# A change to a kernel

A Trainium2 kernel in raw Bass. Each change is traced through the code before it is run; then its result is given, and at the end why.

## The inputs

From the reference program:

~~~python
kernel_name = 'mk_gnn_resnorm_d1_gnn_r8_fbd0d4'
_drawn_inputs = setup_inputs
def setup_inputs(seed: int=0):
    np.random.seed(seed)
    _w = jnp.asarray
    def _rec_inputs():
        import jax
        import jax.numpy as jnp
        _gk = jax.random.key(seed)
        x = -0.0002117 + 1 * jax.random.normal(jax.random.fold_in(_gk, 1), (1250, 1024), jnp.float32)
        src = jax.random.randint(jax.random.fold_in(_gk, 2), (40000,), 0, 1250, jnp.int32)
        dst = jnp.minimum((1250 * jax.random.uniform(jax.random.fold_in(_gk, 3), (40000,)) ** 2.0).astype(jnp.int32), 9999)
        _o = jnp.argsort(dst, stable=True)
        src = src[_o]
        dst = dst[_o]
        return (x, src, dst)
    x, src, dst = _rec_inputs()
    def _L0_gnn_setup():
        import jax, jax.numpy as jnp
        import numpy as np
        N_NODES = 3125
        N_EDGES = 50000
        D = 1024
        def _sage_layer(h, edge_src, edge_dst, deg_inv, W_self, W_neigh, b):
            msg = h[edge_src]
            agg = jax.ops.segment_sum(msg, edge_dst, num_segments=h.shape[0])
            mean = agg * deg_inv[:, None]
            return h @ W_self + mean @ W_neigh + b
        key = jax.random.key(seed)
        ks = jax.random.split(key, 8)
        s = 1.0 / np.sqrt(D)
        return {'x': jax.random.normal(ks[0], (N_NODES, D), dtype=jnp.float32), 'edge_src': jax.random.randint(ks[1], (N_EDGES,), 0, N_NODES, dtype=jnp.int32), 'edge_dst': jax.random.randint(ks[2], (N_EDGES,), 0, N_NODES, dtype=jnp.int32), 'W_self0': jax.random.normal(ks[3], (D, D), dtype=jnp.float32) * s, 'W_neigh0': jax.random.normal(ks[4], (D, D), dtype=jnp.float32) * s, 'b0': jnp.zeros((D,), dtype=jnp.float32), 'W_self1': jax.random.normal(ks[5], (D, D), dtype=jnp.float32) * s, 'W_neigh1': jax.random.normal(ks[6], (D, D), dtype=jnp.float32) * s, 'b1': jnp.zeros((D,), dtype=jnp.float32)}
    _L0_gnn_all = _L0_gnn_setup()
    _L0_gnn_in = {k: v for k, v in _L0_gnn_all.items() if k in ('W_self0', 'W_neigh0', 'b0', 'W_self1', 'W_neigh1', 'b1')}
    del _L0_gnn_all
    return {'x': x, 'src': src, 'dst': dst, 'L0_gnn_W_self0': _L0_gnn_in['W_self0'], 'L0_gnn_W_neigh0': _L0_gnn_in['W_neigh0'], 'L0_gnn_b0': _L0_gnn_in['b0'], 'L0_gnn_W_self1': _L0_gnn_in['W_self1'], 'L0_gnn_W_neigh1': _L0_gnn_in['W_neigh1'], 'L0_gnn_b1': _L0_gnn_in['b1']}
def setup_inputs(seed=0):
    import zlib
    import numpy as np
    out = dict(_drawn_inputs(seed))
    spreads = {'L0_gnn_b0': (0.0, 0.1), 'L0_gnn_b1': (0.0, 0.1)}
    factors = {}
    for name, (base, spread) in spreads.items():
        noise = np.random.default_rng([zlib.crc32(name.encode()), seed]).standard_normal(out[name].shape)
        drawn = base * np.exp(spread * noise) if base else spread * noise
        out[name] = jnp.asarray(drawn.astype(out[name].dtype))
    for name, factor in factors.items():
        out[name] = (out[name] * factor).astype(out[name].dtype)
    return out
~~~

## The kernel

This version passes the check below. Parts that the changes do not touch are left out, as marked.

~~~python
from contextlib import ExitStack
import concourse.bass as bass
from concourse import mybir
ALU = mybir.AluOpType
ACT = mybir.ActivationFunctionType
AX = mybir.AxisListType
F32 = mybir.dt.float32
F16 = mybir.dt.float16
BF16 = mybir.dt.bfloat16
I32 = mybir.dt.int32
U16 = mybir.dt.uint16
RMAX = bass.bass_isa.ReduceOp.max
P = 128
WIN = 24
CK = 2
GR = 2
RING = 4
HOT = 8
LOT = 8
def gnn_kernel(nc, x, src, dst, Wn0, Ws0, b0, Wn1, Ws1, b1, out):
    N, D = x.shape
    E = src.shape[0]
    TP = 128
    EP = 125
    JT = -(-N // TP)
    NP = JT * TP
    LAST = N - (JT - 1) * TP
    KT = D // P
    HD = D // 2
    GE = CK * EP
    NG = E // GE
    NWIN = -(-N // WIN)
    NPAD = NP
    HN = JT * WIN
    assert TP == P and NWIN * WIN <= NPAD and D == P * KT and E == GE * NG and HD <= 512 and HN <= 512
    CH = [420, 420, N - 840]
    CO = [0, 420, 840]
    CD = [420, 420, NP - 840]
    DEG = (6, 7, 2)
    SELF = (4, 5, 3)
    BLK = JT * P
    RE = GR * GE
    NR = NG // GR
    GT = 8
    EARLY = 2
    FRONT = 7
    IT = JT // 2
    KEPT = KT - 1
    FIRST = GT * JT
    MORE = 3 * GT
    assert FIRST + GT + (KEPT - 1) // 2 * MORE == NG
    SAME = 7
    assert GT == KT == HOT == LOT and NR * RE == E
    def groups_of(t):
        if isinstance(t, int) and t == 0:
            return 0, 0
        return GT * t - GT, 2 * GT if isinstance(t, int) and t == JT - 1 else GT
    def at(s0, g, n):
        return (s0 + g if isinstance(s0, int) else g) % n
    assert groups_of(JT - 1)[0] + groups_of(JT - 1)[1] == FIRST
    with ExitStack() as ctx:
        def sb(name, shape, dt):
            return ctx.enter_context(nc.sbuf_tensor(name, shape, dt))
        def sem(name):
            return ctx.enter_context(nc.semaphore(name))
        xz = sb("xz", [P, 2 * JT * D], F16)
        zh = sb("zh", [P, KT + 1, 2, BLK], F16)
        wn = sb("wn", [P, KT + 1, 2, D], F16)
        ws = sb("ws", [P, KT + 1, 2, D], F16)
        A = sb("A", [P, JT, NPAD], U16)
# ... lines 71 to 77 left out
        ident = sb("ident", [P, P], F32)
        ones = sb("ones", [P, P], F32)
# ... lines 80 to 83 left out
        mx = sb("mx", [P, 5 * KT + 16], F32)
        hmx = sb("hmx", [P, 3 * KT], F32)
        S = sb("S", [P, 64], F32)
        nwin_i = sb("nwin_i", [1, 2], I32)
        SG = sb("SG", [P, 2, GR], F32)
# ... lines 89 to 92 left out
        ps = ctx.enter_context(nc.psum_tensor("ps", [P, 8, 512], F32))
# ... lines 94 to 99 left out
        AF = A[:].bitcast(F16)
        A32 = A[:].bitcast(I32)
        QH = HOT * CK * HN
# ... lines 103 to 116 left out
        b1bc = wnf[0:TP, 0, :]
        xres = [wnf[0:TP, 1 + i, :] for i in range(2)]
        ybuf = [wnf[0:TP, 3 + i, :] for i in range(2)]
        obuf = [wnf[0:TP, 5 + i, :] for i in range(2)]
        def raw(w, k, n=1):
            return w[:, k + 1:k + 1 + n].rearrange("p k h d -> p k (h d)").bitcast(F32)
        rounded = scratch[0:TP, 0:NPAD]
        left = scratch[0:TP, NPAD:2 * NPAD]
        rest = nc.dram_tensor("rest", [TP, JT, NPAD], F16).ap()
        slices = lohot[0:TP].rearrange("p s c n -> p (s c n)")[:, 0:2 * CD[2]].rearrange("p (i n) -> p i n", i=2)
        def bank(b, n=2):
            return ps[:, b:b + n, :].rearrange("p b c -> p (b c)")
        col = {}
        def c(name, rows=P):
            i = col.setdefault(name, len(col))
            assert i < 64, name
            return S[0:rows, i:i + 1]
# ... lines 134 to 138 left out
        w_in = {n: sem(f"{n}_in") for n in ("ws0", "wn1", "ws1")}
# ... lines 140 to 142 left out
        A_zeroed = sem("A_zeroed")
# ... lines 144 to 152 left out
        counts_ready = sem("counts_ready")
        counts_copied = sem("counts_copied")
        counts_added = sem("counts_added")
        self_summed = sem("self_summed")
        self_kept = sem("self_kept")
        gram_ready = sem("gram_ready")
        cs_ready = sem("cs_ready")
        passed = sem("passed")
        sums_done = sem("sums_done")
        win_step = sem("win_step")
        max_done = sem("max_done")
        maxes_ready = sem("maxes_ready")
        max_spread = sem("max_spread")
        scale_ready = sem("scale_ready")
# ... lines 167 to 196 left out
        rest_step = sem("rest_step")
        rest_stored = sem("rest_stored")
        rest_in = [sem(f"rest_in{i}") for i in range(2)]
        rest_used = sem("rest_used")
        block = ctx.enter_context(nc.Block())
        WN = {"wn0": (wn, ws, Wn0), "ws0": (ws, ws, Ws0), "wn1": (ws, ws, Wn1), "ws1": (wn, wn, Ws1)}
        ORDER = ["x", "wn0", "b0", "ws0", "wn1", "h", "ws1"]
        SPLIT = ["wn0", "ws0", "wn1", "ws1"]
        MC = {"x": 0} | {n: JT + KT * m for m, n in enumerate(SPLIT)}
        def load_weights(eng, name):
            _, buf, dram = WN[name]
            d = dram.rearrange("(k p) d -> p k d", p=P)
            for k in range(0, KT, 2):
                landed = wn0_in[k // 2] if name == "wn0" else w_in[name]
                eng.dma_start(raw(buf, k, 2), d[:, k:k + 2, :]).then_inc(landed, 16)
        def low_part(eng, name, k):
            n = SPLIT.index(name)
            eng.wait_ge(w_high, n * KT + k + 1)
            w, wr, _ = WN[name]
            eng.scalar_tensor_tensor(w[:, bass.ds(k, 1), 1, :].rearrange("p k d -> p (k d)"),
                                     wr[:, bass.ds(k + 1, 1)].rearrange("p k h d -> p (k h d)").bitcast(F32),
                                     c("s_" + name),
                                     w[:, bass.ds(k, 1), 0, :].rearrange("p k d -> p (k d)"),
                                     ALU.mult, ALU.subtract).then_inc(w_low, 1)
        UNITS, TILES = 3, 3 + 3 * KT
        def load_slices(eng, turn, start, width):
            for j in range(JT):
                if not (isinstance(turn, int) and turn == 0 and j < 2):
                    eng.wait_ge(rest_used, JT * turn + j - 1)
                eng.dma_start(slices[:, j % 2, 0:width], rest[:, j, bass.ds(start, width)]).then_inc(rest_in[j % 2], 16)
        def slice_in(eng, turn, j):
            eng.wait_ge(rest_in[j % 2], 16 * (turn * (JT // 2) + j // 2 + 1))
            return slices[:, j % 2]
        def turned(j):
            return 6 if j == JT - 1 else 2 * (j % 3)
        def apart(eng):
            eng.sem_inc(passed, 1)
# ... lines 234 to 264 left out
            def load_row(i, r, first=False):
                if not first:
                    sp.wait_ge(y_part, 2 * i + r - 1)
                rows = LAST if isinstance(i, int) and 2 * i + r == JT - 1 else TP
                sp.dma_start(xres[r][0:rows], x[bass.ds((2 * i + r) * TP, rows), :]).then_inc(x_again[r], 16)
            def store_row(i, r):
                for h in (1, 0):
                    half = slice(h * HD, (h + 1) * HD)
                    sp.wait_ge(o_ready[h], 2 * i + r + 1)
                    apart(sp)
                    rows = LAST if isinstance(i, int) and 2 * i + r == JT - 1 else TP
                    sp.dma_start(out[bass.ds((2 * i + r) * TP, rows), half], obuf[r][0:rows, half]).then_inc(o_stored[r], 16)
            def tile_slices(t):
                with sp.If(nwin > 1):
                    load_slices(sp, TILES + t, t * TP, TP)
# ... lines 280 to 297 left out
        def _(pool):
            own = [0]
            def link(ins):
                own[0] += 1
                ins.then_inc(pool_step, 1)
                pool.wait_ge(pool_step, own[0])
# ... lines 304 to 308 left out
            pool.iota(iota_lo[:], [[1, P]], base=0, channel_multiplier=0,
                      allow_small_or_imprecise_dtypes=True).then_inc(consts_ready, 1)
            pool.iota(iota_q[:], [[1, HN]], base=0, channel_multiplier=0,
                      allow_small_or_imprecise_dtypes=True).then_inc(consts_ready, 1)
            pool.memset(A32, 0).then_inc(A_zeroed, 1)
            pool.wait_ge(table_ready, 1)
            nwin = pool.value_load(nwin_i[0:1, 0:1], min_val=1, max_val=NWIN)
            def add(s, r, first, base):
                if not first:
                    pool.wait_ge(counts_added, s)
                pool.wait_ge(counts_copied, s + 1)
                apart(pool)
                a = A32[0:TP, :, bass.ds(base, WIN // 2)]
                pool.tensor_tensor(a, a, stage32[0:TP, r], ALU.add).then_inc(counts_added, 1)
            def adds(i):
                _, bases = nc.values_load_multi_w_load_instructions(
                    base_i[0:1, bass.ds(LOT * i, LOT)], engines=[pool.engine], min_val=0,
                    max_val=(NPAD - WIN) // 2, skip_runtime_bounds_check_because="clamped where it is computed")
                for r in range(LOT):
                    add(LOT * i + r, r % RING, isinstance(i, int) and i == 0 and r == 0, bases[r])
            def low_ws0(k, step):
                v = ws[:, bass.ds(k + 1, 1)].rearrange("p k h d -> p (k h d)").bitcast(F32)
                if step == 0:
                    pool.wait_ge(w_high, KT + k + 1)
                    pool.tensor_tensor(v, v, c("s_ws0").to_broadcast([P, 1, D]), ALU.mult).then_inc(ws0_scaled, 1)
                else:
                    pool.wait_ge(ws0_scaled, k + 1)
                    pool.tensor_tensor(ws[:, bass.ds(k, 1), 1, :].rearrange("p k d -> p (k d)"), v,
                                       ws[:, bass.ds(k, 1), 0, :].rearrange("p k d -> p (k d)"),
                                       ALU.subtract).then_inc(w_low, 1)
            def spread(n):
                pool.wait_ge(maxes_ready, n + 1)
                pool.partition_all_reduce(c("all" + ORDER[n]), c("max" + ORDER[n]), P, RMAX).then_inc(max_spread, 1)
            spread(0)
            spread(1)
            pool.wait_ge(A_zeroed, 1)
            spread(2)
            adds(0)
            adds(1)
            spread(3)
            adds(2)
            pool.wait_ge(scale_ready, 3)
            with pool.Fori(3, 6) as i:
                adds(i)
                for m in range(2):
                    low_ws0(i - 3, m)
            with pool.Fori(6, NG // LOT) as i:
                adds(i)
            with pool.If(nwin > 1):
                with pool.Fori(1, nwin) as w:
                    with pool.Fori(0, NG // RING) as i:
                        for r in range(RING):
                            add(w * NG + RING * i + r, r, False, w * (WIN // 2))
            spread(4)
            pool.wait_ge(unit_ready, 3 * (KT - 1))
            pool.memset(zh[:, 0:KT, :, N:NP], 0.0).then_inc(h_tail_zero, 1)
            spread(5)
            spread(6)
            pool.wait_ge(b1_in, 16)
            def residual(i):
                for r in range(2):
                    pool.wait_ge(x_again[r], 16 * (i + 1))
                    pool.tensor_tensor(xres[r], xres[r], b1bc, ALU.add).then_inc(xb_ready, 1)
            with pool.Fori(0, IT) as i:
                residual(i)
        @block.tensor
        def _(pe):
# ... lines 376 to 383 left out
            pe.matmul(ps[:, 5, 0:2 * NG], ones[0:NR, :], eb.rearrange("p a g h -> p (a g h)"), start=True,
                      stop=True).then_inc(edges_spread, 1)
            def count(s, r, slot, banks):
                pe.wait_ge(onehots_made, s + 1)
                if not (isinstance(s, int) and s < banks):
                    pe.wait_ge(counts_copied, s - banks + 1)
                for k in range(CK):
                    ins = pe.matmul(ps[0:TP, 8 - banks + r, 0:HN], lohot[0:EP, slot, k, :],
                                    qhot[0:EP, slot, k, :],
                                    start=(k == 0), stop=(k == CK - 1))
                ins.then_inc(counts_ready, 1)
            def gram(k):
                pe.wait_ge(wn0_in[k // 2], 16)
                for m in range(k, k + 2):
                    top = raw(ws, m).rearrange("p k d -> p (k d)").bitcast(BF16).rearrange(
                        "p (f c t) -> p f c t", f=KT, t=2)
                    for f in range(KT):
                        ins = pe.matmul(ps[:, 6, 0:P], top[:, f, :, 1], top[:, f, :, 1],
                                        start=(m == 0 and f == 0), stop=(m == KT - 1 and f == KT - 1))
                if k == KT - 2:
                    ins.then_inc(gram_ready, 1)
            for j in range(JT):
                pe.wait_ge(x_in[j], 16)
                if j == 2:
                    pe.wait_ge(table_ready, 1)
                if j == JT - 1:
                    pe.wait_ge(maxes_ready, 2)
                elif j >= 3:
                    pe.wait_ge(panel_out, j - 2)
                for k in range(KT):
                    b, o = divmod(k * P, 512)
                    ins = pe.transpose(ps[:, turned(j) + b, o:o + TP], xraw[0:TP, j, k * P:(k + 1) * P],
                                       ident[0:TP, 0:TP])
                ins.then_inc(panel_ready, 1)
                if 2 <= j < 2 + KT // 2:
                    gram(2 * j - 4)
            def panel(i, r, lhs, w, layer):
                t = 2 * i + r
                if layer == 0 and isinstance(t, int) and t < 2:
                    pe.wait_ge(panel_out, JT if t else FRONT)
                else:
                    pe.wait_ge(panel_out, (1 + layer) * JT + t - 1)
                if layer == 1 and isinstance(t, int) and t == 1:
                    pe.wait_ge(pre_ready, 3 * KT)
                s0, n = groups_of(t)
                for k in range(KT):
                    if layer == 0:
                        for g in range(k * n // KT, (k + 1) * n // KT):
                            count(s0 + g, at(s0, g, RING), at(s0, g, HOT), RING)
                        if isinstance(i, int) and t == 0:
                            pe.wait_ge(w_low, k + 1)
                    elif isinstance(i, int) and t == 0:
                        pe.wait_ge(h_low, 3 * (k + 1))
                        pe.wait_ge(w_low, 2 * KT + k + 1)
                    for a, bs in ((0, (0, 1)), (1, (0,))):
                        for b in bs:
                            for half in range(2):
                                ins = pe.matmul(ps[0:TP, 2 * r + half, :], lhs(a, k, t),
                                                w[:, k, b, half * HD:(half + 1) * HD],
                                                start=(k == 0 and a == 0 and b == 0),
                                                stop=(k == KT - 1 and a == 1))
                ins.then_inc(panel_ready, 1)
            def node_tiles(lhs, w, layer):
                for r in range(2):
                    panel(0, r, lhs, w, layer)
                with pe.Fori(1, IT - 1 + layer) as i:
                    for r in range(2):
                        panel(i, r, lhs, w, layer)
                if layer == 0:
                    for r in range(2):
                        panel(IT - 1, r, lhs, w, layer)
# ... lines 455 to 457 left out
            def self_part(f, n, b, counts, start, many):
                for k in range(KT):
                    for g in range(start + (KT * n + k) * many // (3 * KT), start + (KT * n + k + 1) * many // (3 * KT)):
                        count(counts + g, g % RING, g % HOT, RING)
                    if isinstance(f, int) and f == 1 and n == 0:
                        pe.wait_ge(w_low, KT + k + 1)
                    for a, h in ((0, 0), (0, 1), (1, 0)):
                        ins = pe.matmul(ps[:, b, 0:CH[n]], ws[:, k, a, bass.ds(f * P, P)],
                                        xT[h][:, k, CO[n]:CO[n] + CH[n]],
                                        start=(k == 0 and a == 0 and h == 0), stop=(k == KT - 1 and a == 1))
                ins.then_inc(self_summed, 1)
# ... lines 469 to 471 left out
                self_part(1, n, n, FIRST, 0, GT)
            with pe.Fori(1, KT // 2) as v:
                for u in range(2):
                    for n in range(3):
                        pe.wait_ge(self_kept, 6 * v + 3 * u + n - 5)
                        self_part(2 * v + u, n, n, v * MORE + (FIRST + GT - MORE), u * MORE // 2, MORE // 2)
            with pe.If(nwin > 1):
                with pe.Fori(1, nwin) as w:
                    with pe.Fori(0, NG // HOT) as i:
                        for r in range(HOT):
                            count(w * NG + HOT * i + r, r % RING, r, RING)
            pe.wait_ge(counts_copied, nwin * NG)
            for n in range(3):
                self_part(0, n, SELF[n], 0, 0, 0)
            def neighbour_part(f, n, with_rest):
                if not isinstance(f, int):
                    pe.wait_ge(pre_ready, 3 * f + n - 2)
                for j in range(JT):
                    z = [zflat[0:TP, bass.ds((2 * f + 2 + a) * BLK + j * P, P)] for a in range(2)]
                    if with_rest:
                        r = slice_in(pe, UNITS + 3 * f + n, j)
                        for a in range(2):
                            ins = pe.matmul(ps[:, n, 0:CH[n]], z[a], r[:, 0:CH[n]], start=(j == 0 and a == 0),
                                            stop=False)
                        ins.then_inc(rest_used, 1)
                    for a in range(2):
                        ins = pe.matmul(ps[:, n, 0:CH[n]], z[a], AF[0:TP, j, CO[n]:CO[n] + CH[n]],
                                        start=(j == 0 and a == 0 and not with_rest), stop=(j == JT - 1 and a == 1))
                ins.then_inc(unit_ready, 1)
            def neighbours(with_rest):
                for n in range(3):
                    if DEG[n] < 3:
                        pe.wait_ge(self_kept, 3 * KEPT)
                    for j in range(JT):
                        if with_rest:
# ... lines 507 to 565 left out
            def tiles(with_rest):
                tile(0, 0, True, with_rest)
                tile(0, 1, True, with_rest)
                with pe.Fori(1, IT) as i:
                    for r in range(2):
                        tile(i, r, False, with_rest)
# ... lines 572 to 576 left out
        def _(act):
            def take(s, r, banks):
                act.wait_ge(counts_ready, s + 1)
                if not (isinstance(s, int) and s < RING):
                    act.wait_ge(counts_added, s - RING + 1)
                act.activation(stage[0:TP, r], ps[0:TP, 8 - banks + r % banks, 0:HN].rearrange("p (j w) -> p j w", j=JT),
                               ACT.Copy).then_inc(counts_copied, 1)
            act.wait_ge(consts_ready, 2)
            for j in range(JT):
                act.wait_ge(x_in[j], 16)
                act.activation(unread[0:TP], xraw[0:TP, j, :], ACT.Abs,
                               accum_out=mx[0:TP, j:j + 1]).then_inc(sums_done, 1)
                act.wait_ge(sums_done, j + 1)
            def xhigh(j):
                act.wait_ge(panel_ready, j + 1)
                act.activation(xT[0][:, :, j * TP:(j + 1) * TP],
                               bank(turned(j)).rearrange("p (k n) -> p k n", n=P)[:, :, 0:TP],
                               ACT.Copy, scale=c("s_x")).then_inc(high_ready, 1)
            act.wait_ge(scale_ready, 1)
            for j in range(JT - 1):
                xhigh(j)
            def split(name, k):
                n = SPLIT.index(name)
                if name != "wn0":
                    act.wait_ge(w_low, n * KT + k)
                w, wr, _ = WN[name]
                act.activation(w[:, bass.ds(k, 1), 0, :].rearrange("p k d -> p (k d)"),
                               wr[:, bass.ds(k + 1, 1)].rearrange("p k h d -> p (k h d)").bitcast(F32),
                               ACT.Copy, scale=c("s_" + name)).then_inc(w_high, 1)
            def z0out(a, t):
                return zh[0:TP, 1:KT + 1, a, bass.ds(t * P, P)]
            def row_sums(k):
                act.wait_ge(w_in["ws0"], 16 * KT // 2)
                act.activation(wn[:, KT, 0, :], raw(ws, k).rearrange("p k d -> p (k d)"), ACT.Abs,
                               accum_out=mx[:, MC["ws0"] + k:MC["ws0"] + k + 1]).then_inc(sums_done, 1)
                act.wait_ge(sums_done, JT + k + 1)
            def panels(i, layer, splits=None, sums=False):
                for r in range(2):
                    t = 2 * i + r
                    s0, n = groups_of(t)
                    for g in range(n if layer == 0 else GT):
                        if layer == 0:
                            take(s0 + g, at(s0, g, RING), RING)
                        if splits == "ws0":
                            if isinstance(t, int) and t == JT - 1:
                                if g in (3, 4, 5):
                                    split(splits, KT - 6 + g)
                            elif g == 6:
                                split(splits, t - 4)
                        elif splits and g in (1, 5):
                            split(splits, 4 * i - 8 + 2 * r + g // 4)
                        if sums and g < (3 if r else 5):
                            row_sums(5 * r + g)
                    act.wait_ge(panel_ready, (1 + layer) * JT + t + 1)
                    p = bank(2 * r)[0:TP]
                    if layer == 0:
                        act.activation(z0out(0, t), p.rearrange("p (f c) -> p f c", f=KT), ACT.Copy,
                                       scale=2.0 ** -13).then_inc(high_ready, 1)
                    else:
                        act.activation(z1[0][:, bass.ds(t, 1), :].rearrange("p j d -> p (j d)"), p, ACT.Copy,
                                       scale=c("s_z1", TP)).then_inc(high_ready, 1)
            act.wait_ge(scale_ready, 2)
            for k in range(KT):
                split("wn0", k)
            xhigh(JT - 1)
            panels(0, 0)
            panels(1, 0, sums=True)
            act.wait_ge(scale_ready, 3)
            with act.Fori(2, 4) as i:
                panels(i, 0, "ws0")
            panels(4, 0, "ws0")
            act.wait_ge(cs_ready, 1)
            def keep(m, counts, start, many):
                for n in range(3):
                    for g in range(start + n * many // 3, start + (n + 1) * many // 3):
                        take(counts + g, g % RING, RING)
                    act.wait_ge(self_summed, 3 * m + n + 1)
                    act.activation(selfb[:, bass.ds(m * N + CO[n], CH[n])], ps[:, n, 0:CH[n]], ACT.Copy,
                                   scale=c("cs")).then_inc(self_kept, 1)
            keep(0, FIRST, 0, GT)
            with act.Fori(1, KT // 2) as v:
                for u in range(2):
                    keep(2 * v + u - 1, v * MORE + (FIRST + GT - MORE), u * MORE // 2, MORE // 2)
            act.wait_ge(table_ready, 1)
            nwin = act.value_load(nwin_i[0:1, 0:1], min_val=1, max_val=NWIN)
            with act.If(nwin > 1):
                with act.Fori(1, nwin) as w:
                    with act.Fori(0, NG // RING) as i:
                        for r in range(RING):
                            take(w * NG + RING * i + r, r, RING)
            def unit(f, n):
                v = 3 * f + n
                act.wait_ge(pre_ready, v + 1)
                apart(act)
                act.activation(h32[:, n, 0:CH[n]], pre[:, n, 0:CH[n]], ACT.Relu,
                               bias=b0h[:, bass.ds(f, 1)]).then_inc(h32_ready, 1)
                act.wait_ge(h32_ready, v + 1)
                act.activation(zflat[:, bass.ds(2 * f * BLK + CO[n], CH[n])], h32[:, n, 0:CH[n]],
                               ACT.Copy).then_inc(h_high, 1)
# ... lines 676 to 678 left out
            with act.Fori(3, 5) as f:
                for n in range(3):
                    unit(f, n)
            act.wait_ge(scale_ready, 4)
            with act.Fori(5, KT) as f:
                for n in range(3):
# ... lines 685 to 687 left out
            for k in range(2):
                split("wn1", KT - 2 + k)
            act.wait_ge(scale_ready, 5)
            with act.Fori(0, 2) as i:
                panels(i, 1)
            act.wait_ge(scale_ready, 6)
            with act.Fori(2, 4) as i:
                panels(i, 1, "ws1")
            panels(4, 1)
            def finish(i, r, first):
                t = 2 * i + r
                act.wait_ge(var_ready, t + 1)
                act.activation(ln[0:TP, r, 1:2], ln[0:TP, r, 0:1], ACT.Sqrt).then_inc(std_ready, 1)
                act.wait_ge(shift_ready, t + 1)
                if not first:
                    act.wait_ge(o_stored[r], 32 * i)
                act.activation(obuf[r][:, 0:HD], ybuf[r][:, 0:HD], ACT.Identity, bias=ln[0:TP, r, 3:4],
                               scale=ln[0:TP, r, 2:3]).then_inc(o_ready[0], 1)
# ... lines 706 to 711 left out
        def _(dve):
            own = [0]
            def link(ins):
                own[0] += 1
                ins.then_inc(dve_step, 1)
                dve.wait_ge(dve_step, own[0])
# ... lines 718 to 737 left out
            R = 1.5 * 2.0 ** 23
# ... lines 739 to 761 left out
            def find_q(step):
                bb = basebc[0:EP].rearrange("p (g h c) -> p h c g", h=GR, c=1).to_broadcast([EP, GR, CK, NR])
                qv = q[0:EP]
                step(dve.tensor_tensor(qv.rearrange("p (h c) g -> p h c g", h=GR),
                                       dv.rearrange("p (h c) g -> p h c g", h=GR), bb, ALU.subtract))
                step(dve.tensor_scalar(tmp, qv, 0.0, None, ALU.is_ge))
                step(dve.scalar_tensor_tensor(tmp, qv, float(WIN), tmp, ALU.is_lt, ALU.mult))
                step(dve.tensor_tensor(qv, qv, hiv, ALU.add))
                step(dve.tensor_tensor(qv, qv, tmp, ALU.mult))
                step(dve.tensor_scalar(qv, qv, -1.0, None, ALU.add))
            tmp = inside[0:EP]
            find_q(link)
            def onehots(s, r, row):
                if not (isinstance(s, int) and s < HOT):
                    dve.wait_ge(counts_ready, s - HOT + 1)
                for k in range(CK):
                    b = (r % GR) * CK + k
                    dve.tensor_scalar(lohot[0:EP, r, k, :], iota_lo[0:EP, :], lo[0:EP, b, bass.ds(row, 1)],
                                      None, ALU.is_equal)
                    ins = dve.tensor_scalar(qhot[0:EP, r, k, :], iota_q[0:EP, :], q[0:EP, b, bass.ds(row, 1)],
                                            None, ALU.is_equal)
                ins.then_inc(onehots_made, 1)
            def pow2(name, source):
                link(dve.tensor_scalar(c("t_" + name), source, 2.0 ** -40, None, ALU.max))
                link(dve.tensor_scalar(c("p_" + name).bitcast(I32), c("t_" + name).bitcast(I32), 0x7F800000, None,
                                       ALU.bitwise_and))
                link(dve.reciprocal(c("r_" + name), c("p_" + name)))
            def scale(name):
                n = ORDER.index(name)
                dve.wait_ge(max_spread, n + 1)
                pow2(name, c("all" + name))
                link(dve.tensor_scalar(c("s_" + name), c("r_" + name), 8192.0, None, ALU.mult))
            def signal(s):
                dve.sem_inc(s, 1)
            def tensor_max(name, n, cols):
                dve.tensor_reduce(c("max" + name), mx[:, cols:cols + n], AX.X, ALU.max).then_inc(maxes_ready, 1)
            def wmax(name, k):
                dve.wait_ge(w_in[name], 16 * KT // 2)
                dve.tensor_reduce(mx[:, bass.ds(MC[name] + k // 2, 1)],
                                  WN[name][1][:, bass.ds(k + 1, 2)].rearrange("p k h d -> p (k h d)").bitcast(F32),
                                  AX.X, ALU.max, apply_absolute_value=True).then_inc(max_done, 1)
            def xlow(j):
                dve.wait_ge(high_ready, j + 1)
                dve.scalar_tensor_tensor(xT[1][:, :, j * TP:(j + 1) * TP],
                                         bank(turned(j)).rearrange("p (k n) -> p k n", n=P)[:, :, 0:TP],
                                         c("s_x"), xT[0][:, :, j * TP:(j + 1) * TP],
                                         ALU.mult, ALU.subtract).then_inc(panel_out, 1)
            def ahead(s0, n):
                for s in range(s0, s0 + n):
                    onehots(s, s % HOT, s // GR)
            dve.wait_ge(sums_done, JT)
            tensor_max("x", JT, 0)
            ahead(0, EARLY)
            scale("x")
            signal(scale_ready)
            for j in range(FRONT - 1):
                xlow(j)
            dve.wait_ge(gram_ready, 1)
            squares = wn[:, KT].rearrange("p h d -> p (h d)").bitcast(F32)[:, 0:P]
            link(dve.tensor_tensor(squares, ps[:, 6, 0:P], ident[:], ALU.mult))
            dve.tensor_reduce(c("maxwn0"), squares, AX.X, ALU.max).then_inc(maxes_ready, 1)
            xlow(FRONT - 1)
            dve.wait_ge(max_spread, ORDER.index("wn0") + 1)
            root = c("t_wn0").bitcast(I32)
            link(dve.tensor_scalar(c("t_wn0"), c("allwn0"), 2.0 ** -80, None, ALU.max))
            link(dve.tensor_scalar(root, root, 23, None, ALU.logical_shift_right))
            link(dve.tensor_scalar(root, root, 127, None, ALU.add))
            link(dve.tensor_scalar(c("p_wn0").bitcast(I32), root, 1, 23, ALU.logical_shift_right,
                                   ALU.logical_shift_left))
# ... lines 831 to 838 left out
            dve.tensor_reduce(c("maxb0"), b0c[:], AX.X, ALU.max,
                              apply_absolute_value=True).then_inc(maxes_ready, 1)
            def low(t, r, layer):
                dve.wait_ge(high_ready, (1 + layer) * JT + t + 1)
                p = bank(2 * r)[0:TP]
                if layer == 0:
                    dve.scalar_tensor_tensor(zh[0:TP, 1:KT + 1, 1, bass.ds(t * P, P)],
                                             p.rearrange("p (f c) -> p f c", f=KT), 2.0 ** -13,
                                             zh[0:TP, 1:KT + 1, 0, bass.ds(t * P, P)],
                                             ALU.mult, ALU.subtract).then_inc(panel_out, 1)
                else:
                    dve.scalar_tensor_tensor(z1[1][:, bass.ds(t, 1), :].rearrange("p j d -> p (j d)"), p,
                                             c("s_z1", TP), z1[0][:, bass.ds(t, 1), :].rearrange("p j d -> p (j d)"),
                                             ALU.mult, ALU.subtract).then_inc(panel_out, 1)
            def nothing(i, m):
                pass
            def z_tile(i, r, extra=None):
                t = 2 * i + r
                s0, n = groups_of(t)
                for g in range(n):
                    if not (isinstance(t, int) and s0 + g < EARLY):
                        onehots(s0 + g, at(s0, g, HOT), (s0 + g) // GR if isinstance(s0, int) else
                                t * (GT // GR) + (g - GT) // GR)
                    if g == 6:
                        low(t - 1, 1 - r, 0)
                    if extra:
                        extra(g)
            def max_ws0(g):
                if g == 4:
                    dve.wait_ge(sums_done, JT + KT)
                    tensor_max("ws0", KT, MC["ws0"])
                if g == 7:
                    scale("ws0")
                    signal(scale_ready)
            def mul(o, a, b, f=1.0):
                link(dve.scalar_tensor_tensor(c(o), c(a), f, c(b), ALU.mult, ALU.mult))
# ... lines 875 to 880 left out
            mul("bound", "p_x", "pw", 4.0)
            dve.wait_ge(max_spread, ORDER.index("b0") + 1)
            link(dve.tensor_tensor(c("bound"), c("bound"), c("allb0"), ALU.add))
            pow2("h", c("bound"))
# ... lines 885 to 887 left out
            signal(cs_ready)
            mul("ca", "p_x", "p_wn0", 2.0 ** -13)
            mul("ca", "ca", "s_h")
            link(dve.reciprocal(c("r_ca"), c("ca")))
            link(dve.tensor_scalar(b0h[:], b0c[:], c("s_h"), None, ALU.mult))
            z_tile(JT // 2 - 1, 0, lambda g: low_part(dve, "ws0", {1: 3, 7: 4}[g]) if g in (1, 7) else None)
            z_tile(JT // 2 - 1, 1, lambda g: low_part(dve, "ws0", g - 5) if g in (10, 11, 12) else None)
            for g in range(GT):
                onehots(FIRST + g, g, (FIRST + g) // GR)
                if g == 3:
                    low(JT - 1, 1, 0)
            with dve.Fori(1, KT // 2) as v:
                for g in range(MORE):
                    onehots(v * MORE + (FIRST + GT - MORE + g), g % HOT,
                            v * (MORE // GR) + (FIRST + GT - MORE + g) // GR)
            def groups(i, extra):
                for r in range(2):
                    if not (isinstance(i, int) and i == 0 and r == 0):
                        low(2 * i + r - 1, 1 - r, 1)
                    for m in range(2):
                        extra(i, 2 * r + m)
            nwin = dve.value_load(nwin_i[0:1, 0:1], min_val=1, max_val=NWIN)
            with dve.If(nwin > 1):
                with dve.Fori(1, nwin) as w:
                    dve.wait_ge(onehots_made, w * NG)
                    n_step = [0]
                    def step(ins):
                        n_step[0] += 1
                        ins.then_inc(win_step, 1)
                        dve.wait_ge(win_step, (w - 1) * 7 + n_step[0])
# ... lines 918 to 920 left out
                    with dve.Fori(0, NG // HOT) as i:
                        for r in range(HOT):
                            onehots(w * NG + HOT * i + r, r, i * (HOT // GR) + r // GR)
            dve.wait_ge(counts_added, nwin * NG)
            apart(dve)
            with dve.If(nwin > 1):
# ... lines 927 to 939 left out
            def hlow(f, n):
                dve.wait_ge(h_high, 3 * f + n + 1)
                dve.tensor_tensor(zflat[:, bass.ds((2 * f + 1) * BLK + CO[n], CH[n])], h32[:, n, 0:CH[n]],
                                  zflat[:, bass.ds(2 * f * BLK + CO[n], CH[n])], ALU.subtract).then_inc(h_low, 1)
                dve.tensor_reduce(hmx[:, bass.ds(3 * f + n, 1)], h32[:, n, 0:CH[n]], AX.X,
                                  ALU.max).then_inc(hmax_done, 1)
            def unit(f, n):
                v = 3 * f + n
                dve.wait_ge(unit_ready, v + 1)
                dve.tensor_tensor(pre[:, n, 0:CH[n]], ps[:, n, 0:CH[n]], dinvbc[:, CO[n]:CO[n] + CH[n]],
                                  ALU.mult).then_inc(dsum, 1)
                dve.wait_ge(dsum, v + 1)
                if isinstance(f, int) and f == 0:
                    dve.scalar_tensor_tensor(pre[:, n, 0:CH[n]], ps[:, SELF[n], 0:CH[n]], c("cs"), pre[:, n, 0:CH[n]],
                                             ALU.mult, ALU.add).then_inc(pre_ready, 1)
                else:
                    dve.tensor_tensor(pre[:, n, 0:CH[n]], pre[:, n, 0:CH[n]],
                                      selfb[:, bass.ds((f - 1) * N + CO[n], CH[n])], ALU.add).then_inc(pre_ready, 1)
            def units(f, lows=False):
                for n in range(3):
                    if isinstance(f, int) and f == 0:
                        d = dinvbc[:, CO[n]:CO[n] + CD[n]]
                        link(dve.reciprocal(d, d))
                    unit(f, n)
                    if n:
                        hlow(f, n - 1)
                    elif not (isinstance(f, int) and f == 0):
                        hlow(f - 1, 2)
                    if lows and n:
                        low_part(dve, "wn1", 2 * f - 11 + n)
# ... lines 970 to 974 left out
            tensor_max("wn1", KT // 2, MC["wn1"])
# ... lines 976 to 997 left out
            groups(1, lambda i, m: wmax("ws1", 2 * m))
            dve.wait_ge(max_done, 2 * (KT // 2))
            tensor_max("ws1", KT // 2, MC["ws1"])
# ... lines 1001 to 1004 left out
                groups(i, lambda i, m: low_part(dve, "ws1", 4 * i - 8 + m))
# ... lines 1006 to 1049 left out
_INS = ["x", "src", "dst", "L0_gnn_W_neigh0", "L0_gnn_W_self0", "L0_gnn_b0", "L0_gnn_W_neigh1", "L0_gnn_W_self1",
        "L0_gnn_b1"]
def kernel(**inputs):
# ... lines 1053 to 1058 left out
    for name in _INS:
        a = _np.ascontiguousarray(inputs[name])
        arrays[f"in_{name}"] = a
        args.append(nc.dram_tensor(f"in_{name}", a.shape, _mybir.dt.from_np(a.dtype), kind="ExternalInput").ap())
    args.append(nc.dram_tensor("out_0", inputs["x"].shape, _mybir.dt.float32, kind="ExternalOutput").ap())
# ... lines 1064 to 1067 left out
~~~

## The check

Each version is built for the chip and then run in the instruction-level simulator with its race detector on. The run must end, and the outputs must be finite and agree with the reference within bounds. A version can fail by a data race, a semaphore race, a deadlock, NaN or inf, wrong values, a read of memory that it has not written, or a refusal by the build. The simulator fills memory that was never written with NaN and refuses most reads of bytes that still belong to an earlier tile.

## Change 1, to the kernel above

~~~diff
--- before.py
+++ after.py
@@ -42,19 +42,19 @@
     RE = GR * GE
     NR = NG // GR
     GT = 8
-    EARLY = 2
+    EARLY = 1
     FRONT = 7
     IT = JT // 2
     KEPT = KT - 1
-    FIRST = GT * JT
+    FIRST = GT * (JT - 1)
     MORE = 3 * GT
-    assert FIRST + GT + (KEPT - 1) // 2 * MORE == NG
+    assert FIRST + 2 * GT + (KEPT - 1) // 2 * MORE == NG
     SAME = 7
     assert GT == KT == HOT == LOT and NR * RE == E
     def groups_of(t):
         if isinstance(t, int) and t == 0:
             return 0, 0
-        return GT * t - GT, 2 * GT if isinstance(t, int) and t == JT - 1 else GT
+        return GT * t - GT, GT
     def at(s0, g, n):
         return (s0 + g if isinstance(s0, int) else g) % n
     assert groups_of(JT - 1)[0] + groups_of(JT - 1)[1] == FIRST
@@ -120,6 +120,7 @@
         obuf = [wnf[0:TP, 5 + i, :] for i in range(2)]
         def raw(w, k, n=1):
             return w[:, k + 1:k + 1 + n].rearrange("p k h d -> p k (h d)").bitcast(F32)
+        diags = wn[:, KT].rearrange("p h d -> p (h d)").bitcast(F32)[:, 0:2 * P].rearrange("p (i c) -> p i c", i=2)
         rounded = scratch[0:TP, 0:NPAD]
         left = scratch[0:TP, NPAD:2 * NPAD]
         rest = nc.dram_tensor("rest", [TP, JT, NPAD], F16).ap()
@@ -156,6 +157,8 @@
         self_summed = sem("self_summed")
         self_kept = sem("self_kept")
         gram_ready = sem("gram_ready")
+        diag_ready = sem("diag_ready")
+        diag_spread = sem("diag_spread")
         cs_ready = sem("cs_ready")
         passed = sem("passed")
         sums_done = sem("sums_done")
@@ -200,7 +203,7 @@
         rest_used = sem("rest_used")
         block = ctx.enter_context(nc.Block())
         WN = {"wn0": (wn, ws, Wn0), "ws0": (ws, ws, Ws0), "wn1": (ws, ws, Wn1), "ws1": (wn, wn, Ws1)}
-        ORDER = ["x", "wn0", "b0", "ws0", "wn1", "h", "ws1"]
+        ORDER = ["b0", "ws0", "wn1", "h", "ws1"]
         SPLIT = ["wn0", "ws0", "wn1", "ws1"]
         MC = {"x": 0} | {n: JT + KT * m for m, n in enumerate(SPLIT)}
         def load_weights(eng, name):
@@ -339,13 +342,11 @@
             def spread(n):
                 pool.wait_ge(maxes_ready, n + 1)
                 pool.partition_all_reduce(c("all" + ORDER[n]), c("max" + ORDER[n]), P, RMAX).then_inc(max_spread, 1)
+            pool.wait_ge(A_zeroed, 1)
             spread(0)
-            spread(1)
-            pool.wait_ge(A_zeroed, 1)
-            spread(2)
             adds(0)
             adds(1)
-            spread(3)
+            spread(1)
             adds(2)
             pool.wait_ge(scale_ready, 3)
             with pool.Fori(3, 6) as i:
@@ -359,11 +360,11 @@
                     with pool.Fori(0, NG // RING) as i:
                         for r in range(RING):
                             add(w * NG + RING * i + r, r, False, w * (WIN // 2))
-            spread(4)
+            spread(2)
             pool.wait_ge(unit_ready, 3 * (KT - 1))
             pool.memset(zh[:, 0:KT, :, N:NP], 0.0).then_inc(h_tail_zero, 1)
-            spread(5)
-            spread(6)
+            spread(3)
+            spread(4)
             pool.wait_ge(b1_in, 16)
             def residual(i):
                 for r in range(2):
@@ -402,12 +403,12 @@
                                         start=(m == 0 and f == 0), stop=(m == KT - 1 and f == KT - 1))
                 if k == KT - 2:
                     ins.then_inc(gram_ready, 1)
-            for j in range(JT):
+            def turn(j):
                 pe.wait_ge(x_in[j], 16)
                 if j == 2:
                     pe.wait_ge(table_ready, 1)
                 if j == JT - 1:
-                    pe.wait_ge(maxes_ready, 2)
+                    pe.wait_ge(scale_ready, 2)
                 elif j >= 3:
                     pe.wait_ge(panel_out, j - 2)
                 for k in range(KT):
@@ -415,8 +416,24 @@
                     ins = pe.transpose(ps[:, turned(j) + b, o:o + TP], xraw[0:TP, j, k * P:(k + 1) * P],
                                        ident[0:TP, 0:TP])
                 ins.then_inc(panel_ready, 1)
-                if 2 <= j < 2 + KT // 2:
-                    gram(2 * j - 4)
+            def spread_diag(m):
+                pe.wait_ge(diag_ready, m + 1)
+                pe.matmul(ps[:, 7, m * P:(m + 1) * P], ones[:], diags[:, m, :], start=True,
+                          stop=True).then_inc(diag_spread, 1)
+            for j in range(3):
+                turn(j)
+            spread_diag(0)
+            gram(0)
+            gram(2)
+            turn(3)
+            gram(4)
+            turn(4)
+            turn(5)
+            gram(6)
+            turn(6)
+            spread_diag(1)
+            for j in range(7, JT):
+                turn(j)
             def panel(i, r, lhs, w, layer):
                 t = 2 * i + r
                 if layer == 0 and isinstance(t, int) and t < 2:
@@ -428,7 +445,8 @@
                 s0, n = groups_of(t)
                 for k in range(KT):
                     if layer == 0:
-                        for g in range(k * n // KT, (k + 1) * n // KT):
+                        late = KT // 2 if isinstance(t, int) and t == 1 else 0
+                        for g in range(max(k - late, 0) * n // (KT - late), max(k + 1 - late, 0) * n // (KT - late)):
                             count(s0 + g, at(s0, g, RING), at(s0, g, HOT), RING)
                         if isinstance(i, int) and t == 0:
                             pe.wait_ge(w_low, k + 1)
@@ -475,13 +493,14 @@
                     for n in range(3):
                         pe.wait_ge(self_kept, 6 * v + 3 * u + n - 5)
                         self_part(2 * v + u, n, n, v * MORE + (FIRST + GT - MORE), u * MORE // 2, MORE // 2)
+            self_part(0, 2, SELF[2], NG - GT - 2 * GT, 2 * GT, 3 * GT)
             with pe.If(nwin > 1):
                 with pe.Fori(1, nwin) as w:
                     with pe.Fori(0, NG // HOT) as i:
                         for r in range(HOT):
                             count(w * NG + HOT * i + r, r % RING, r, RING)
             pe.wait_ge(counts_copied, nwin * NG)
-            for n in range(3):
+            for n in range(2):
                 self_part(0, n, SELF[n], 0, 0, 0)
             def neighbour_part(f, n, with_rest):
                 if not isinstance(f, int):
@@ -593,7 +612,7 @@
                                bank(turned(j)).rearrange("p (k n) -> p k n", n=P)[:, :, 0:TP],
                                ACT.Copy, scale=c("s_x")).then_inc(high_ready, 1)
             act.wait_ge(scale_ready, 1)
-            for j in range(JT - 1):
+            for j in range(FRONT + 1):
                 xhigh(j)
             def split(name, k):
                 n = SPLIT.index(name)
@@ -619,8 +638,8 @@
                             take(s0 + g, at(s0, g, RING), RING)
                         if splits == "ws0":
                             if isinstance(t, int) and t == JT - 1:
-                                if g in (3, 4, 5):
-                                    split(splits, KT - 6 + g)
+                                if g in (1, 3, 5):
+                                    split(splits, KT - 3 + g // 2)
                             elif g == 6:
                                 split(splits, t - 4)
                         elif splits and g in (1, 5):
@@ -638,7 +657,8 @@
             act.wait_ge(scale_ready, 2)
             for k in range(KT):
                 split("wn0", k)
-            xhigh(JT - 1)
+            for j in range(FRONT + 1, JT):
+                xhigh(j)
             panels(0, 0)
             panels(1, 0, sums=True)
             act.wait_ge(scale_ready, 3)
@@ -657,6 +677,8 @@
             with act.Fori(1, KT // 2) as v:
                 for u in range(2):
                     keep(2 * v + u - 1, v * MORE + (FIRST + GT - MORE), u * MORE // 2, MORE // 2)
+            for g in range(GT):
+                take(NG - GT + g, g % RING, RING)
             act.wait_ge(table_ready, 1)
             nwin = act.value_load(nwin_i[0:1, 0:1], min_val=1, max_val=NWIN)
             with act.If(nwin > 1):
@@ -806,22 +828,26 @@
                                          bank(turned(j)).rearrange("p (k n) -> p k n", n=P)[:, :, 0:TP],
                                          c("s_x"), xT[0][:, :, j * TP:(j + 1) * TP],
                                          ALU.mult, ALU.subtract).then_inc(panel_out, 1)
+            def spread_max(name, m):
+                dve.wait_ge(diag_spread, m + 1)
+                link(dve.tensor_reduce(c("all" + name), ps[:, 7, m * P:(m + 1) * P], AX.X, ALU.max))
             def ahead(s0, n):
                 for s in range(s0, s0 + n):
                     onehots(s, s % HOT, s // GR)
             dve.wait_ge(sums_done, JT)
-            tensor_max("x", JT, 0)
+            link(dve.tensor_reduce(c("maxx"), mx[:, 0:JT], AX.X, ALU.max))
+            dve.tensor_scalar(diags[:, 0, :], ident[:], c("maxx"), None, ALU.mult).then_inc(diag_ready, 1)
             ahead(0, EARLY)
-            scale("x")
+            spread_max("x", 0)
+            pow2("x", c("allx"))
+            link(dve.tensor_scalar(c("s_x"), c("r_x"), 8192.0, None, ALU.mult))
             signal(scale_ready)
             for j in range(FRONT - 1):
                 xlow(j)
             dve.wait_ge(gram_ready, 1)
-            squares = wn[:, KT].rearrange("p h d -> p (h d)").bitcast(F32)[:, 0:P]
-            link(dve.tensor_tensor(squares, ps[:, 6, 0:P], ident[:], ALU.mult))
-            dve.tensor_reduce(c("maxwn0"), squares, AX.X, ALU.max).then_inc(maxes_ready, 1)
+            dve.tensor_tensor(diags[:, 1, :], ps[:, 6, 0:P], ident[:], ALU.mult).then_inc(diag_ready, 1)
             xlow(FRONT - 1)
-            dve.wait_ge(max_spread, ORDER.index("wn0") + 1)
+            spread_max("wn0", 1)
             root = c("t_wn0").bitcast(I32)
             link(dve.tensor_scalar(c("t_wn0"), c("allwn0"), 2.0 ** -80, None, ALU.max))
             link(dve.tensor_scalar(root, root, 23, None, ALU.logical_shift_right))
@@ -891,7 +917,7 @@
             link(dve.reciprocal(c("r_ca"), c("ca")))
             link(dve.tensor_scalar(b0h[:], b0c[:], c("s_h"), None, ALU.mult))
             z_tile(JT // 2 - 1, 0, lambda g: low_part(dve, "ws0", {1: 3, 7: 4}[g]) if g in (1, 7) else None)
-            z_tile(JT // 2 - 1, 1, lambda g: low_part(dve, "ws0", g - 5) if g in (10, 11, 12) else None)
+            z_tile(JT // 2 - 1, 1, lambda g: low_part(dve, "ws0", g // 2 + 4) if g in (2, 4, 6) else None)
             for g in range(GT):
                 onehots(FIRST + g, g, (FIRST + g) // GR)
                 if g == 3:
@@ -900,6 +926,8 @@
                 for g in range(MORE):
                     onehots(v * MORE + (FIRST + GT - MORE + g), g % HOT,
                             v * (MORE // GR) + (FIRST + GT - MORE + g) // GR)
+            for g in range(GT):
+                onehots(NG - GT + g, g, (NG - GT + g) // GR)
             def groups(i, extra):
                 for r in range(2):
                     if not (isinstance(i, int) and i == 0 and r == 0):
~~~

### Trace

1. Hunks in order.
 - Constants: EARLY 2→1, FIRST 80→72, the assert, groups_of(9) 16→8 groups.
 - New `diags`, [P, 2, 128] fp32 inside `wn[:, KT]`; new semaphores diag_ready and diag_spread.
 - ORDER loses "x" and "wn0"; pool `spread` calls renumbered 0..4, the A_zeroed wait moved up.
 - PE: transposes become `turn(j)`; `spread_diag(m)` writes bank 7, columns m*128 on; turn(9) waits scale_ready 2.
 - PE panel: counts of tile 1 fall in k = 4..7.
 - PE: new `self_part(0, 2, SELF[2], NG - GT - 2 * GT, 2 * GT, 3 * GT)` in bank 3; the final loop drops to n = 0, 1.
 - ACT: xhigh 0..7 then 8..9; ws0 splits at g = 1, 3, 5; `take(NG - GT + g, ...)` added for 8 groups.
 - DVE: x and wn0 maxima through `diags`; low_part at g = 2, 4, 6; 8 one-hot groups added.

2. Constants. N = 1250, so JT = 10, NP = 1280, KT = 8, GE = 250, NG = 160, KEPT = 7, MORE = 24. The new assert gives 72 + 16 + 3*24 = 160. groups_of(9) = (64, 8), ending at 72 = FIRST. Both asserts hold.

3. The x maximum. Does anything read `diags[:, 0]` or bank 7 too early? DVE waits `sums_done, JT`, links the reduce into maxx, writes the diagonal and increments diag_ready. PE waits diag_ready 1, multiplies by `ones[:]` into bank 7 columns 0:128 and increments diag_spread; DVE waits diag_spread 1. Each output column is the sum of one diagonal value and zeros, so every partition holds all 128 maxima and the free-axis reduce gives the global one. The operands are fp32 in SBUF, the output is PSUM, and DVE has one PSUM input. Whether `xraw` or `unread` overlays this part of wn stands in left-out lines. The printed chain is ordered.

4. The wn0 maximum, and a cycle between turns and xlow? PE order is turn 0..2, spread_diag(0), gram 0 and 2, turn 3, gram 4, turns 4 and 5, gram 6, turn 6, spread_diag(1), turns 7..9. DVE does xlow 0..5, which need turns 0..5, then waits gram_ready, which follows gram(6). turn(6) waits panel_out 4, already reachable. DVE writes diag 1, then xlow(6) after turn(6). spread_diag(1) follows, then turn(7) waits panel_out 5 and turn(8) waits 6. ACT does xhigh 0..7 before scale_ready 2, needing only turn(7). No cycle appears there.

5. Banks 6 and 7. turn(9) uses banks 6 and 7, `turned(9)` = 6, and waits scale_ready 2. The second signal is in left-out lines around 831, after the printed root computation. In DVE program order the reads of banks 6 and 7 precede that computation, and spread_max is linked, while the diag_spread wait follows the gram read's increment. The first bank-4 count (s = 0) is issued in panel(0, 1), which waits `panel_out, JT`. The Trainium skill treats any two engines in one bank and quadrant together as a collision; here the semaphore chain separates them.

6. ORDER and maxes_ready. x and wn0 no longer increment maxes_ready; b0 is its first increment, matching spread(0)'s wait for 1. ws0 is index 1, wn1 2, h 3, ws1 4; `scale` and the b0 wait take their counts from ORDER.index. Counts match, and MC is separate from ORDER.

7. Tile 1 and tile 9. For t = 1, late = 4: k = 4 gives range(0, 2), k = 7 gives range(6, 8); k < 4 gives empty ranges. All 8 groups are counted. EARLY = 1 makes s = 0 ahead and z_tile(0, 1) starts at s = 1. For t = 9, ACT splits 5, 6, 7 at g = 1, 3, 5, and the DVE lambda gives g // 2 + 4 = 5, 6, 7 at g = 2, 4, 6. split(5) waits w_low 13, meaning parts 0..4, the last of which DVE makes at t = 8, g = 7 after split(4) at t = 8, g = 6. This interlocks forward only.

8. Group accounting after FIRST, on all three engines. DVE: 72..79, then v*24 + 56 + g: v = 1 gives 80..103, v = 2 gives 104..127, v = 3 gives 128..151; the added loop gives 152..159. onehots_made ends at 160 for window 0. ACT: keep(0) takes 72..79, the loop takes 80..151, and the added loop takes 152..159. PE: `self_part(1, n, n, FIRST, 0, GT)` counts 72..79; the loop counts 80..151, for example v = 3, u = 1, n = 2, k = 7: 12 + 23*12//24 = 23, and 128 + 23 = 151.

9. Which groups does the new PE call count? Its arguments are f = 0, n = 2, b = 3, counts = 160 - 8 - 16 = 136, start = 16, many = 24. The range is `start + (KT * n + k) * many // (3 * KT)`. At k = 0 that is 16 + 16*24//24 = 32, ending at 33; at k = 7 it is 39. So `count(counts + g, ...)` receives 168, then up to 175, rather than 152..159. Subtracting 2 * GT from counts already cancels the (KT * n) offset of 16, and start adds another 16.

10. Following s = 168. The first line of count is `pe.wait_ge(onehots_made, s + 1)`, so PE waits for 169. PE has by then finished counts 0..151, so counts_ready stands at 152. DVE's added one-hots wait counts_ready s - HOT + 1: 145 for s = 152, up to 152 for s = 159. All pass, and onehots_made reaches 160. ACT's first added take waits counts_ready 153, which only PE's next count could supply.

11. Could the multi-window branch supply 169? With nwin = 1 no more one-hots come and DVE stops at `counts_added, nwin * NG`, 160, which pool cannot reach because ACT copies only 152. With nwin > 1 DVE passes `onehots_made, w * NG` = 160, then the first onehots(160) waits counts_ready 153. PE, still before its own window block, waits for 169. Neither moves in either case. PE is in order, so no later count can pass the blocked wait.

12. Remaining places. Bank 3: DVE's low(9) reads banks 2 and 3 before it makes one-hot group 76, and PE is far past that group before writing bank 3. self_summed gains an increment after 21; ACT's largest printed wait on it is 3*6 + 3 = 21, so it is unaffected. The dropped n = 2 of the final loop is replaced in the same bank by the new call.

13. Ranking. The diagonal maxima, the split order and the bank reuse close by printed waits, apart from left-out aliases. The new self_part call numbers its groups 168..175 while only 160 exist before PE must advance, and this blocks PE, ACT, pool and DVE on every schedule. The forecast is a deadlock, at PE's wait for onehots_made 169.

Verdict before the run: it deadlocks (chance of passing: 3 in 100).

### Result

The version deadlocked.

~~~text
DeadlockException: Deadlock detected!
simulate(): machine quiescent with 5 timeline(s) still parked — deadlock:
  The program has branches, so an instruction said to be still to come may never run.
  Core 0: PE is stuck at I-2828 (EventSemaphore, just before kernel.py:392): onehots_made (Sem132) is 160 and must be >= 169. DVE I-8781 (TensorScalarPtr, kernel.py:803) would have added 1, but DVE has gone past it and it hasn't run.
  Core 0: DVE is stuck at I-9012 (EventSemaphore, just before kernel.py:958): counts_added (Sem135) is 152 and must be >= 160. PL I-1132 (TensorTensor, kernel.py:325) adds 1 on each pass of its loop, and PL is stuck in that loop at I-1131; 11 more instructions would add to it.
  Core 0: PL is stuck at I-1131 (EventSemaphore, just before kernel.py:325): counts_copied (Sem134) is 152 and must be >= 153. ACT I-6447 (Activation, kernel.py:601) would add 1, but comes 1 instruction after I-6446, where ACT is stuck; 11 more instructions would add to it.
  Core 0: ACT is stuck at I-6446 (EventSemaphore, just before kernel.py:601): counts_ready (Sem133) is 152 and must be >= 153. PE I-2830 (Matmult, kernel.py:392) would add 1, but comes 2 instructions after I-2828, where PE is stuck; 15 more instructions would add to it.
  Core 0: SP is stuck at I-76 (DMACopy, kernel.py:214): self_summed (Sem136) is 21 and must be >= 24. PE I-2882 (Matmult, kernel.py:483) would add 1, but comes 47 instructions after I-2828, where PE is stuck; 2 more instructions would add to it.
~~~

## Trying a fix

Step 9 found it: `PE is stuck` with `onehots_made` at 160 and 169 needed, because `start` repeats the offset 2 * GT that `counts` already cancels. The repair must make the eight counts 152 to 159. A `start` of 0 gives that: 136 + 16 + k.

~~~diff
--- before.py
+++ after.py
@@ -494,5 +494,5 @@
                         pe.wait_ge(self_kept, 6 * v + 3 * u + n - 5)
                         self_part(2 * v + u, n, n, v * MORE + (FIRST + GT - MORE), u * MORE // 2, MORE // 2)
-            self_part(0, 2, SELF[2], NG - GT - 2 * GT, 2 * GT, 3 * GT)
+            self_part(0, 2, SELF[2], NG - GT - 2 * GT, 0, 3 * GT)
             with pe.If(nwin > 1):
                 with pe.Fori(1, nwin) as w:
~~~

At k = 0 to 7 the range yields g = 16 to 23, so the groups are 152 to 159, slots 0 to 7 and banks 4 to 7, as DVE and ACT expect. All four counters reach 160, and the last two self parts bring `self_summed` to 24, which SP awaits. Bank 3 stays held until DVE's unit 0 reads it. The remaining risk is a race or wrong values past the old stop, perhaps in left-out lines; a pass is likely. Chance of passing: 89 in 100.

The patched version passed the check.

The run confirms that PE, ACT and Pool get past group 151, that DVE gets past its wait for `counts_added` 160, and that the outputs agree with the reference; it was not run on a chip. The patch cures the fault by numbering the eight groups as the one-hots and takes do, adds no wait, and gives up no part of the change. The other printed calls of `self_part` number their groups rightly, so none needs mending. That several windows work is not proven, since `nwin` is 1 here: the report has DVE's wait for `counts_added`, `nwin * NG`, at 160.

## Why change 1 failed

The rule is in the loop of `self_part`: `start + (KT * n + k) * many // (3 * KT)` already contains the chunk's own offset n * many // 3, so `start` is where chunk 0 would begin, and a call for one chunk must not add that offset again.

The earlier kernel was safe because its calls that count groups run all three chunks from one `start`, while its final loop passes many = 0 and counts nothing. The waits are the kernel's own semaphores, so a chip should hang too (not run).

The trace in hindsight. Steps 9 and 10 decided it and hold, and step 11 gave the chain through ACT, Pool and DVE. Step 12 did not follow SP, whose wait for `self_summed` 24 is in left-out lines; 21 + 1 + 2 makes 24 once PE can go on. Steps 3 and 5 left the `xraw` and `unread` overlays and the second scale signal to left-out lines; the patched version keeps those changes and passes, so the simulator accepts them.

To carry over. When a call to a helper that interleaves counted work is added for one chunk only, evaluate its index formula at that chunk's n, and compare first and last group number with what the producing and consuming loops make. What matters is the sum: `counts + start` must be the number at which chunk 0 would begin, here 136, however it is divided between the two arguments, provided that `g % RING` and `g % HOT` still give the bank and slot that the other engines use.
